# A change to a kernel

A Trainium2 kernel in raw Bass. Each change is traced through the code before it is run; then its result is given, and at the end why.

## The inputs

The reference program's inputs, by name, type and shape:

~~~text
x: float32 [4, 1024, 256]
ctx_1024: float32 [4, 77, 256]
L0_xattn_Wq: float32 [256, 1024]
L0_xattn_bq: float32 [1024]
L0_xattn_Wk: float32 [256, 1024]
L0_xattn_bk: float32 [1024]
L0_xattn_Wv: float32 [256, 1024]
L0_xattn_bv: float32 [1024]
L0_xattn_Wo: float32 [1024, 256]
L0_xattn_bo: float32 [256]
L0_xattn_gamma: float32 [256]
L0_xattn_beta: float32 [256]
L0_ffn_Wg: float32 [256, 32]
L0_ffn_W1: float32 [32, 256, 128]
L0_ffn_W2: float32 [32, 128, 256]
L0_ffn_W3: float32 [32, 256, 128]
L0_ffn_Ws1: float32 [256, 256]
L0_ffn_Ws2: float32 [256, 256]
L0_ffn_Ws3: float32 [256, 256]
~~~

## The kernel

This version passes the check below. Parts that the changes do not touch are left out, as marked.

~~~python
from contextlib import ExitStack
import concourse.bass as bass
# ... lines 3 to 8 stand in the diff
ACT = mybir.ActivationFunctionType
AX = mybir.AxisListType.X
P = 128
BANK = 512
RSQRT_SEED = 0x5F3759DF
NEWTON = 3
RSQRT_OPS = 3 + 3 * NEWTON
def attention_moe_kernel(nc, x, ctx, Wq, bq, Wk, bk, Wv, bv, Wo, bo, gamma, beta,
                         Wg, W1, W2, W3, Ws1, Ws2, Ws3, out):
    B, S, D = x.shape
    SK = ctx.shape[1]
# ... lines 20 to 22 left out
    E, _, H = W1.shape
    HS = Ws1.shape[1]
# ... lines 25 to 31 left out
    HKP = CK * P
    BK = B * SK
    HB = BANK // SK
    SB = -(-NH // HB)
    TG = 4
    GT = TG * P
    NT = T // P
    NG = NT // TG
    CAP = 4 * T * TOPK // E
    REG = CAP + P
    DUMMY = E * REG
    TRASH = DUMMY + P
    ROW = D + 2 * E
# ... lines 45 to 58 stand in the diff
    lists = nc.dram_tensor("expert_lists", [TRASH + P, ROW], F32, kind="Internal").ap()
    xn2T_d = nc.dram_tensor("xn2T_d", [NG, P, KC * GT], F32, kind="Internal").ap()
    x2_d = nc.dram_tensor("x2_d", [T, D], F32, kind="Internal").ap()
    y_d = nc.dram_tensor("y_d", [YROWS, D], F32, kind="Internal").ap()
    with ExitStack() as stack:
        def sb(name, shape, dt=F32, scope=stack):
            return scope.enter_context(nc.sbuf_tensor(name, shape, dt))
        def sem(name):
# ... lines 67 to 72 left out
        A = avo[:, :, 0:KC * HK].rearrange("p b (k n) -> p k b n", k=KC)
        VO = avo[:, :, KC * HK:AVO].rearrange("p b (c n) -> p b c n", c=CK)
# ... lines 75 to 77 left out
        assert KC * HD + TG * D <= a_at and a_at + B * AVO <= E * EW
        ident = sb("ident", [P, P])
        before = sb("before", [P, P], BF16)
# ... lines 81 to 86 left out
        block_m = sb("block_m", [P, 2], I32)
        block_e = sb("block_e", [P, 2], I32)
# ... lines 89 to 128 left out
        sh = sm[:, 1, 0:KC * GT].rearrange("p (k n) -> p k n", k=KC)
        count = sb("count", [P, E])
        fill_at = sb("fill_at", [P, E], I32)
        nblk_i = sb("nblk_i", [P, 2, E], I32)
        nblk = sb("nblk", [P, E])
        upto = sb("upto", [P, E, E])
        blocks_upto = sb("blocks_upto", [P, E])
        past = sb("past", [P, 2, E])
# ... lines 137 to 143 stand in the diff
        ssum = sb("ssum", [P, 2, NH], scope=p1)
        sinv = sb("sinv", [P, 2, NH], scope=p1)
        res = sb("res", [P, TG, D], scope=p1)
        scaled = sb("scaled", [P, TG, D], scope=p1)
        xres = sb("xres", [P, 2, TG, D], scope=p1)
        x2 = sb("x2", [P, 2, TG, D], scope=p1)
        rows = sb("rows", [P, 2, TG, ROW], scope=p1)
        xn2T = sb("xn2T", [P, KC, GT], scope=p1)
# ... lines 152 to 165 left out
        topi = sb("topi", [P, TG, 8], U32, scope=p1)
# ... lines 167 to 172 left out
        base_e = sb("base_e", [P, TG, E], scope=p1)
        slot_e = sb("slot_e", [P, TG, E], scope=p1)
        pairs_e = sb("pairs_e", [P, TG, TOPK, E], scope=p1)
        picked = sb("picked", [P, TG, TOPK, E], scope=p1)
        slotf = sb("slotf", [P, TG, TOPK], scope=p1)
        slot = sb("slot", [P, 2, TG, TOPK], U32, scope=p1)
        nupto = scaled[:, :, :].rearrange("p t d -> p (t d)").rearrange("p (e f) -> p e f", e=E)
        p1.close()
# ... lines 181 to 187 stand in the diff
        base = sb("base", [P, NT, D])
        final_at = RING * TOPK * TG * D
        gate_at = final_at + RING * TG * D
        assert gate_at + 2 * KC * GT <= E * EW
        ysum = big[:, 0:final_at].rearrange("p (i k t d) -> p i k t d", i=RING, k=TOPK, t=TG)
        final = big[:, final_at:gate_at].rearrange("p (i t d) -> p i t d", i=RING, t=TG)
        sg_end = big[:, gate_at:gate_at + KC * GT].rearrange("p (k n) -> p k n", k=KC)
        sh_end = big[:, gate_at + KC * GT:gate_at + 2 * KC * GT].rearrange("p (k n) -> p k n", k=KC)
# ... lines 196 to 198 left out
        def bank(i, n=1):
            return psum[:, i * BANK:(i + n) * BANK]
        scores_ps, pt_ps, o_ps, m_ps = bank(0, 3), bank(3, 3), bank(6), bank(7)
        def head_scores(h0, h1):
            at = h0 // HB * BANK + h0 % HB * SK
            return scores_ps[:, at:at + (h1 - h0) * SK]
        s = {n: sem(n) for n in """consts_raw consts upto_raw upto_ready
# ... lines 206 to 214 left out
            count_psum tab_step fill_ready tab_psum tab_ready
            s_psum s_silu s_gated z_psum z_added
            xbT_psum xbT_sbuf eh_psum eg_ready eh_ready ehT_psum ehT_sbuf yrow_ready eo_psum eo_ready
# ... lines 218 to 223 left out
        ld_x = [sem(f"ld_xblk{i}") for i in range(NX)]
        scattered = [sem(f"scattered{i}") for i in range(NX)]
# ... lines 226 to 230 left out
        def wait(eng, name, n):
            if not isinstance(n, int) or n > 0:
                eng.wait_ge(s[name] if isinstance(name, str) else name, n)
        def counter(eng, name, first, by):
            due = eng.alloc_register(f"due_{name}")
            eng.reg_mov(due, first)
            def wait_due(n):
                if isinstance(n, int):
                    wait(eng, name, n)
                else:
                    eng.wait_ge(s[name], due)
                    eng.reg_add(due, due, by)
# ... lines 243 to 245 left out
        def live(j, p):
            return not isinstance(j, int) or 0 <= 2 * j + p < NG
# ... lines 248 to 253 left out
        def phase1(eng, step):
            for g in range(2):
                for t in range(TG):
                    step(0, g, t)
            with eng.Fori(1, NG // 2) as j:
                for p in range(2):
                    for t in range(TG):
                        step(j, p, t)
# ... lines 262 to 284 stand in the diff
        products += [("k", j) for j in range(HP)]
        products += [("wq", j) for j in range(HP)]
        products += [("v", j) for j in range(HP)]
        products += [("a", d, 2 * j + i) for j in range(HP) for d in range(KC) for i in range(2)]
        for d in range(KC):
            products += [("vo", d, h) for h in range(NH)]
            products += [("voT", d, b, c) for b in range(B) for c in range(0, CK, 4)]
        number = {q: i for i, q in enumerate(products)}
# ... lines 293 to 297 left out
        def p0_moved(eng, *qs):
            for e in ("act", "dve"):
                last = max((moved_by[e].index(q) for q in qs if mover[q] == e), default=None)
                if last is not None:
                    eng.wait_ge(s["p0_" + e], last + 1)
        def p0_bank(q):
            return bank(number[q] % 8)
        def phase0_over(eng):
            eng.wait_ge(s["ln1_ready"], 1)
            eng.wait_ge(s["p0_act"], len(moved_by["act"]))
            eng.wait_ge(s["p0_dve"], len(moved_by["dve"]))
        def phase1_over(eng):
            for p in range(2):
                eng.wait_ge(lists_ready[p], 16 * TG * TOPK * NG // 2)
                eng.wait_ge(x2_stored[p], 16 * NG // 2)
            eng.wait_ge(s["xn2T_stored"], 16 * NG)
            eng.wait_ge(s["weights_ready"], NG)
            eng.wait_ge(s["xnT_sbuf"], NT + 1)
        block = stack.enter_context(nc.Block())
        @block.sync
        def _(sp):
# ... lines 319 to 338 left out
            def load_x(j, p, t):
                sp.dma_start(xin[:, t, :], xt[bass.ds(wrap(num(j, p, t), NT) * P, P), :]).then_inc(ld_xin[t], 16)
# ... lines 341 to 343 left out
            def load_experts(e0, e1, name):
                for k in range(KC):
                    for i, w in enumerate((W1, W3)):
                        at = (2 * k + i) * H
                        sp.dma_start(ew[:, e0:e1, at:at + H], w[e0:e1, k * P:(k + 1) * P, :].rearrange("e p n -> p e n")
# ... lines 349 to 353 left out
            sp.dma_start(lists[DUMMY:DUMMY + P, :], dummy_rows[:, :]).then_inc(s["dummy_filled"], 16)
            phase0_over(sp)
            def step(j, p, t):
# ... lines 357 to 360 left out
                if live(j, p):
                    sp.dma_start(y_d[bass.ds(num(j, p, t) * GT, GT), :].rearrange("(p r) d -> p r d", p=P),
                                 zero[:, :].unsqueeze(1).to_broadcast([P, TG, D])).then_inc(s["zeroed"], 16)
                if t == 2 and live(j, p):
                    wait(sp, "x2_ready", num(*ago(j, p, 1)) * TG)
                    sp.dma_start(xres[:, p, :, :], xt[bass.ds(num(j, p) * GT, GT), :]
                                 .rearrange("(t p) d -> p t d", p=P)).then_inc(ld_xres[p], 16)
                if t == 3 and live(*ago(j, p, 1)):
                    jh, ph = ago(j, p, 1)
                    wait(sp, "x2_ready", (num(jh, ph) + 1) * TG)
                    sp.dma_start(x2_d[bass.ds(num(jh, ph) * GT, GT), :].rearrange("(t p) d -> p t d", p=P),
                                 x2[:, ph, :, :]).then_inc(x2_stored[ph], 16)
                if t == 1 and live(*ago(j, p, 2)):
                    jh, ph = ago(j, p, 2)
                    wait(sp, "xn2T_sbuf", (num(jh, ph) + 1) * 2)
                    sp.dma_start(xn2T_d[bass.ds(num(jh, ph), 1), :, :].rearrange("o p n -> (o p) n"),
# ... lines 377 to 380 left out
            with sp.Fori(1, NG // 2 - 1) as j:
# ... lines 382 to 422 left out
            fill_from = [sp.alloc_register(f"fill{k}") for k in range(E // 4)]
            for e in range(0, E, E // 4):
                sp.reg_load(fill_from, fill_at[0:1, e:e + E // 4])
                for r in fill_from:
                    at = sp.snap(r, min_val=0, max_val=DUMMY - P)
                    sp.dma_start(lists[bass.ds(at, P), :], filler[:, :]).then_inc(s["filled"], 16)
            for g in range(2):
                store_base(g)
                load_x2g(g + 2)
# ... lines 432 to 446 stand in the diff
            for p in range(2):
                sp.wait_ge(base_stored[p], 16 * MID // 2)
            for g in range(MID, NG):
# ... lines 450 to 460 stand in the diff
            def load_y(g):
                wait(sp, "ysum_step", (g - RING + 1) * TOPK)
                for k in range(TOPK):
                    sp.dma_start(ysum[:, g % RING, k, :, :], y_d[g * GT + k * T:(g + 1) * GT + k * T, :]
                                 .rearrange("(t p) d -> p t d", p=P)).then_inc(ld_y[g % RING], 16)
            def store_final(g):
                wait(sp, "ysum_step", (g + 1) * TOPK)
# ... lines 468 to 478 left out
        def _(pool):
            kw = dict(allow_small_or_imprecise_dtypes=True)
            raw = [pool.memset(ident[:, :], 0.0),
# ... lines 482 to 485 left out
                   pool.iota(iota_e[:, :], [[1, E]], base=0, channel_multiplier=0, **kw),
                   pool.iota(region[:, :], [[REG, E]], base=-TRASH, channel_multiplier=-1, **kw),
                   pool.iota(region0[:, :], [[REG, E]], base=0, channel_multiplier=0, **kw),
                   pool.iota(trash_p[:, :], [[0, 1]], base=TRASH, channel_multiplier=1, **kw),
                   pool.iota(block_m[:, :], [[P, 2]], base=0, channel_multiplier=1),
                   pool.iota(block_i[:, :], [[P, 2]], base=0, channel_multiplier=1, **kw),
                   pool.iota(pair[:, :, :], [[P, TG], [T, TOPK]], base=0, channel_multiplier=1, **kw),
                   pool.memset(dummy_rows[:, :], 0.0)]
            for ins in raw:
# ... lines 495 to 502 stand in the diff
                               pattern=[[1, P]], channel_multiplier=-1).then_inc(s["consts_raw"], 1)
            pool.wait_ge(s["consts_raw"], len(raw) + 4)
            pool.memset(zero[:, :], 0.0).then_inc(s["consts"], 1)
            phase0_over(pool)
            pool.memset(upto[:, :, :], 1.0).then_inc(s["upto_raw"], 1)
            pool.wait_ge(s["upto_raw"], 1)
            pool.affine_select(out=upto[:, :, :], in_=upto[:, :, :], compare_op=ALU.is_ge, fill=0.0, base=0,
                               pattern=[[1, E], [-1, E]], channel_multiplier=0).then_inc(s["upto_ready"], 1)
            pool.wait_ge(s["ld_bc"], 32)
            slots_due = counter(pool, "slot_ready", 1, 1)
            def step(j, p, t):
                if live(j, p):
                    wait(pool, "inverted", num(j, p, t) + 1)
                    e3 = sm[:, t % 2, 0:HK].rearrange("p (h k) -> p h k", h=NH)
                    pool.tensor_tensor(e3, e3, sinv[:, t % 2, :].unsqueeze(2).to_broadcast([P, NH, SK]), ALU.mult
                                       ).then_inc(s["probs_ready"], 1)
                if t == 0 and live(*ago(j, p, 1)):
                    jh, ph = ago(j, p, 1)
                    wait(pool, ld_xres[ph], (jh + 1) * 16)
                    pool.tensor_tensor(xres[:, ph, :, :], xres[:, ph, :, :],
                                       beta_b[:, :].unsqueeze(1).to_broadcast([P, TG, D]), ALU.add
                                       ).then_inc(s["xb_ready"], 1)
                if t >= 2 and live(*ago(j, p, 2)):
# ... lines 526 to 531 left out
                    for tt in ((0, 1) if t == 2 else (2, 3)):
                        for k in range(TOPK):
                            pool.indirect_dma_start(
                                out=lists, out_offset=bass.IndirectOffsetOnAxis(ap=slot[:, ph, tt, k:k + 1], axis=0),
                                in_=rows[:, ph, tt, :], in_offset=None).then_inc(lists_ready[ph], 16)
# ... lines 537 to 539 left out
            outputs_due = counter(pool, "eo_ready", NX + 1, 1)
            def scatter_block(i, q):
                wait(pool, "yrow_ready", i * NX + (q + 1))
                outputs_due(i * NX + (q + 1))
                pool.indirect_dma_start(
                    out=y_d, out_offset=bass.IndirectOffsetOnAxis(ap=yrow[:, q:q + 1], axis=0),
                    in_=eo[:, q, :], in_offset=None).then_inc(scattered[q], 16)
            for q in range(NX):
                scatter_block(0, q)
            with pool.Fori(1, TURNS) as i:
                for q in range(NX):
                    scatter_block(i, q)
        def p0_copy(eng, dst, src, bias=None):
            if eng == "act":
                if bias is None:
                    return nc.scalar.activation(dst, src, ACT.Copy)
# ... lines 556 to 558 left out
            return nc.vector.tensor_scalar(dst, src, bias, None, ALU.add)
        def p0_move(e, q):
# ... lines 561 to 566 left out
            if kind == "wq":
                return nc.scalar.activation(wqT[:, q[1], :], src[:, 0:D], ACT.Copy, accum_out=wq_sum[:, q[1]:q[1] + 1])
# ... lines 569 to 578 left out
            if kind == "voT":
                _, d, b, c = q
# ... lines 581 to 585 left out
        def _(act):
# ... lines 587 to 593 left out
            def norm_x(j, p, t):
# ... lines 595 to 597 left out
                nc.scalar.activation(xn[:, t, :], xin[:, t, :], ACT.Identity, scale=ln1g[:, p, t, 0:1],
                                     bias=ln1g[:, p, t, 1:2]).then_inc(s["xn_ready"], 1)
            def move_xnT(j, p, t):
                wait(act, "scores_psum", (num(j, p, t) - 1) * SB)
                wait(act, "xt_psum", num(j, p, t) + 1)
                nc.scalar.activation(xnT[:, t % 2, :, :].rearrange("p k n -> p (k n)"), pt_ps[:, HKP:HKP + D], ACT.Copy
                                     ).then_inc(s["xnT_sbuf"], 1)
            def move_xn2T(jh, ph, half):
# ... lines 606 to 608 left out
                nc.scalar.activation(xn2T[:, :, half * 2 * P:(half + 1) * 2 * P],
                                     m_ps.rearrange("p (k n) -> p k n", k=KC), ACT.Copy).then_inc(s["xn2T_sbuf"], 1)
# ... lines 611 to 615 left out
            def step(j, p, t):
                jh, ph = ago(j, p, 1)
                j2, p2 = ago(j, p, 2)
                if t == 1 and live(j2, p2):
                    wait(act, "slot_e_ready", num(j2, p2))
                    wait(act, "prefix_psum", num(j2, p2) + 1)
                    nc.scalar.activation(pos[:, :, :].rearrange("p t e -> p (t e)"), m_ps[:, 0:TG * E], ACT.Copy
# ... lines 623 to 631 left out
                if live(j, p):
# ... lines 633 to 635 left out
                    for h in range(NH):
                        if h % HB == 0:
                            wait(act, "nmax_ready", n * 2 + (1 if h < 2 * HB else 2))
                        last = nc.scalar.activation(sm[:, t % 2, h * SK:(h + 1) * SK], head_scores(h, h + 1), ACT.Exp,
                                                    bias=nmax[:, t % 2, h:h + 1], accum_out=ssum[:, t % 2, h:h + 1])
                        if h % HB == HB - 1 or h == NH - 1:
                            last.then_inc(s["exped"], 1)
# ... lines 643 to 645 left out
                if live(jm, pm):
                    m = num(jm, pm, tm)
                    for c in range(0, CK, 4):
# ... lines 649 to 651 left out
                        nc.scalar.activation(pT[:, tm % 2, c:c + k, :].rearrange("p c n -> p (c n)"),
                                             pt_ps[:, c * P:(c + k) * P], ACT.Copy).then_inc(s["pT_sbuf"], 1)
# ... lines 654 to 656 left out
                if t == 3 and live(jh, ph):
                    wait(act, "lshifted", num(jh, ph))
                    wait(act, "logits_psum", num(jh, ph) + 1)
                    nc.scalar.activation(logits[:, :, :].rearrange("p t e -> p (t e)"), m_ps[:, 0:TG * E], ACT.Copy
                                         ).then_inc(s["logits_sbuf"], 1)
                if t == 2 and live(jh, ph):
                    for tt in range(TG):
                        wait(act, lists_ready[ph], jh * (16 * TG * TOPK))
                        wait(act, "nmr3_ready", num(jh, ph) + 1)
                        nc.scalar.activation(rows[:, ph, tt, 0:D], x2[:, ph, tt, :], ACT.Identity,
                                             scale=nw3[:, 2, tt:tt + 1], bias=nmr3[:, tt:tt + 1]
# ... lines 668 to 670 left out
            def shared_silu(g, c):
                wait(act, "s_gated", (g - 1) * 2 + (c + 1))
                wait(act, "s_psum", g * 2 + (c + 1))
                nc.scalar.activation((sg if g < MID else sg_end)[:, c, :], bank(c), ACT.Silu).then_inc(s["s_silu"], 1)
            act.wait_ge(s["pt_psum"], NT * 3)
            shared_silu(0, 0)
            shared_silu(0, 1)
            drain(step, 2, TG)
            shared_silu(1, 0)
            drain(step, TG + 1, 2 * TG - 1)
            shared_silu(1, 1)
            for g in range(2, MID):
# ... lines 683 to 698 stand in the diff
        def rsqrt(dve, name, base, var, eps, w):
            def after(i):
                dve.wait_ge(s[name], base + i)
            nc.vector.tensor_scalar(w[:, 0, :], var, eps, None, ALU.add).then_inc(s[name], 1)
            after(1)
            nc.vector.tensor_scalar(w[:, 1, :].bitcast(I32), w[:, 0, :].bitcast(I32), 1, None, ALU.logical_shift_right
                                    ).then_inc(s[name], 1)
            after(2)
            nc.vector.tensor_scalar(w[:, 2, :].bitcast(I32), w[:, 1, :].bitcast(I32), -1.0, float(RSQRT_SEED),
                                    ALU.mult, ALU.add).then_inc(s[name], 1)
            for k in range(NEWTON):
                after(3 + 3 * k)
                nc.vector.tensor_tensor(w[:, 3, :], w[:, 2, :], w[:, 2, :], ALU.mult).then_inc(s[name], 1)
                after(4 + 3 * k)
                nc.vector.scalar_tensor_tensor(w[:, 1, :], w[:, 3, :], -0.5, w[:, 0, :], ALU.mult, ALU.mult
                                               ).then_inc(s[name], 1)
                after(5 + 3 * k)
                nc.vector.scalar_tensor_tensor(w[:, 2, :], w[:, 1, :], 1.5, w[:, 2, :], ALU.add, ALU.mult
                                               ).then_inc(s[name], 1)
        @block.vector
        def _(dve):
# ... lines 720 to 726 left out
            def shift_wq():
                dve.wait_ge(s["p0_act"], moved_by["act"].index(("wq", HP - 1)) + 1)
                dve.wait_ge(s["bq_ready"], 1)
                nc.vector.scalar_tensor_tensor(wq_shift[:, :], wq_sum[:, :], -1.0 / D, bq_d[:, :], ALU.mult, ALU.add
                                               ).then_inc(s["wq_shift_ready"], 1)
                dve.wait_ge(s["wq_shift_ready"], 1)
                for j in range(HP):
                    nc.vector.tensor_scalar(wqT[:, j, :], wqT[:, j, :], wq_shift[:, j:j + 1], None, ALU.add
# ... lines 735 to 737 left out
            for q in products:
                if q[0] == "ctx" and q[1] == B - 1:
                    p0_moved(dve, ("bias",))
                    nc.vector.tensor_scalar(bq_d[:, :], biasT[:, 0:HP], 1.0 / D, None, ALU.mult
                                            ).then_inc(s["bq_ready"], 1)
                    nc.vector.tensor_scalar(bo_h[:, :], biasT[:, 3 * HP:NB], 1.0 / NH, None, ALU.mult
# ... lines 744 to 755 left out
                if q == norm_at:
# ... lines 757 to 761 left out
                    nc.vector.scalar_tensor_tensor(nw1[:, 3, :], mv1[:, :, 0], -1.0, nw1[:, 2, :], ALU.mult, ALU.mult
                                                   ).then_inc(s["ln1_step"], 1)
                    dve.wait_ge(s["ln1_step"], RSQRT_OPS + 2)
                    nc.vector.tensor_scalar(ln1[:, :, 1], nw1[:, 3, :], 1.0, None, ALU.add).then_inc(s["ln1_ready"], 1)
            def group_ln1(j, p):
                wait(dve, "xn_ready", (num(j, p) - 1) * TG)
                nc.vector.tensor_scalar(ln1g[:, p, :, :], ln1[:, bass.ds(wrap(num(j, p), NG) * TG, TG), :], 1.0, None, ALU.mult
# ... lines 769 to 777 left out
            def second_norm(jh, ph):
# ... lines 779 to 782 left out
                for t in range(TG):
                    wait(dve, "mv2_ready", g * TG + (t + 1))
                    wait(dve, "x2_ready", (g - 1) * TG + (t + 1))
                    nc.vector.scalar_tensor_tensor(scaled[:, t, :], res[:, t, :], mv2[:, t, 0:1], gamma_b[:, :],
                                                   ALU.subtract, ALU.mult).then_inc(s["scaled_ready"], 1)
                rsqrt(dve, "ln2_step", g * RSQRT_OPS, mv2[:, :, 1], EPS_ATT, nw2)
            def third_norm(jh, ph):
# ... lines 790 to 792 left out
                for t in range(TG):
# ... lines 794 to 796 left out
                    nc.vector.scalar_tensor_tensor(x2[:, ph, t, :], scaled[:, t, :], nw2[:, 2, t:t + 1],
                                                   xres[:, ph, t, :], ALU.mult, ALU.add).then_inc(s["x2_ready"], 1)
# ... lines 799 to 808 left out
                nc.vector.scalar_tensor_tensor(nmr3[:, :], mv3[:, :, 0], -1.0, nw3[:, 2, :], ALU.mult, ALU.mult
# ... lines 810 to 812 left out
            def shift_logits(jh, ph):
# ... lines 814 to 817 left out
                nc.vector.tensor_tensor(lexp[:, :, :], logits[:, :, :], over_e(lmax[:, :]), ALU.subtract
                                        ).then_inc(s["lshifted"], 1)
            def choose(jh, ph):
                g = num(jh, ph)
                wait(dve, "lexped", g + 1)
                nc.vector.tensor_reduce(lsum[:, :], lexp[:, :, :], AX, ALU.add).then_inc(s["lsum_ready"], 1)
# ... lines 824 to 826 left out
                nc.vector.tensor_tensor(prob[:, :, :], lexp[:, :, :], over_e(linv[:, :]), ALU.mult
# ... lines 828 to 842 left out
                with nc.allow_low_precision(reason="sums of at most one 1"):
                    nc.vector.tensor_reduce(mask[:, :, :], onehot[:, :, :, :].rearrange("p t k e -> p t e k"), AX,
                                            ALU.add).then_inc(s["mask_ready"], 1)
                wait(dve, "mask_ready", g + 1)
                nc.vector.tensor_reduce(gsum[:, :], mask[:, :, :].rearrange("p t e -> p e t"), AX, ALU.add
                                        ).then_inc(s["gsum_ready"], 1)
                wait(dve, "pair_ready", g)
                nc.vector.tensor_tensor(pairs_e[:, :, :, :].rearrange("p t k e -> p (t k) e"),
                                        onehot[:, :, :, :].rearrange("p t k e -> p (t k) e"),
                                        pair[:, :, :].rearrange("p t k -> p (t k)").unsqueeze(2)
                                        .to_broadcast([P, TG * TOPK, E]), ALU.mult).then_inc(s["pairs_e_ready"], 1)
                wait(dve, "prefix_psum", g)
                wait(dve, "gsum_ready", g + 1)
                nc.vector.tensor_tensor(before_sum[:, 1 - ph, :], before_sum[:, ph, :], gsum[:, :], ALU.add
                                        ).then_inc(s["earlier_ready"], 1)
                wait(dve, "pairs_e_ready", g + 1)
# ... lines 859 to 865 stand in the diff
                                        ).then_inc(s["weights_ready"], 1)
            def place(jh, ph):
                g = num(jh, ph)
                wait(dve, "pos_sbuf", g + 1)
                nc.vector.tensor_scalar(valid[:, :, :], pos[:, :, :], float(CAP), None, ALU.is_lt
                                        ).then_inc(s["valid_ready"], 1)
                nc.vector.tensor_tensor(base_e[:, :, :], pos[:, :, :],
                                        region[:, :].unsqueeze(1).to_broadcast([P, TG, E]), ALU.add
                                        ).then_inc(s["base_ready"], 1)
                wait(dve, "base_ready", g + 1)
                nc.vector.tensor_tensor(slot_e[:, :, :], base_e[:, :, :], valid[:, :, :], ALU.mult
                                        ).then_inc(s["slot_e_ready"], 1)
                wait(dve, "slot_e_ready", g + 1)
                nc.vector.tensor_tensor(picked[:, :, :, :], onehot[:, :, :, :],
                                        slot_e[:, :, :].unsqueeze(2).to_broadcast([P, TG, TOPK, E]), ALU.mult
                                        ).then_inc(s["picked_ready"], 1)
                wait(dve, "picked_ready", g + 1)
                nc.vector.tensor_reduce(slotf[:, :, :], picked[:, :, :, :], AX, ALU.add).then_inc(s["slotf_ready"], 1)
                wait(dve, "slotf_ready", g + 1)
                nc.vector.tensor_scalar(slot[:, ph, :, :], slotf[:, :, :], trash_p[:, 0:1], None, ALU.add
                                        ).then_inc(s["slot_ready"], 1)
            def step(j, p, t):
# ... lines 888 to 910 left out
                if live(jm, pm):
# ... lines 912 to 914 left out
                    nc.vector.tensor_tensor(res[:, tm, :], o_ps[:, 0:D], xn[:, tm, :], ALU.add
# ... lines 916 to 926 left out
            def shared_gate(g, c):
# ... lines 928 to 930 left out
                nc.vector.tensor_tensor(sh_out[:, c, :], sg_in[:, c, :], bank(2 + c), ALU.mult).then_inc(s["s_gated"], 1)
            def add_shared(g):
                if g < MID:
                    wait(dve, ld_x2g[g % 2], g // 2 * 16 + 16)
                for half in range(2):
                    wait(dve, "z_psum", g * 2 + (half + 1))
                    to = x2g[g % 2][:, 2 * half:2 * half + 2, :] if g < MID else base[:, g * TG + 2 * half:g * TG + 2 * half + 2, :]
                    to = to.rearrange("p t d -> p (t d)")
                    nc.vector.tensor_tensor(to, to, bank(4 + half), ALU.add).then_inc(s["z_added"], 1)
            dve.wait_ge(s["pt_psum"], NT * 3)
            shared_gate(0, 0)
            shared_gate(0, 1)
            drain(step, 3, TG)
            shared_gate(1, 0)
            add_shared(0)
            drain(step, TG + 1, 2 * TG - 1)
            tab_ops = [0]
            def tab_op(ins):
# ... lines 949 to 955 stand in the diff
            tab_op(nc.vector.tensor_scalar(nblk_i[:, 0, :], count[:, :], float(P - 1), None, ALU.add))
            tab_op(nc.vector.tensor_scalar(nblk_i[:, 1, :], nblk_i[:, 0, :], P.bit_length() - 1, None,
                                           ALU.logical_shift_right))
            tab_op(nc.vector.tensor_copy(nblk[:, :], nblk_i[:, 1, :]))
            dve.wait_ge(s["upto_ready"], 1)
            tab_op(nc.vector.tensor_tensor(nupto[:, :, :], upto[:, :, :],
                                           nblk[:, :].unsqueeze(1).to_broadcast([P, E, E]), ALU.mult))
            tab_op(nc.vector.tensor_reduce(blocks_upto[:, :], nupto[:, :, :], AX, ALU.add))
            tab_op(nc.vector.tensor_tensor(past[:, :, :], blocks_upto[:, :].unsqueeze(1).to_broadcast([P, 2, E]),
                                           block_i[:, :].unsqueeze(2).to_broadcast([P, 2, E]), ALU.is_le))
            tab_op(nc.vector.tensor_tensor(pastn[:, :, :], past[:, :, :],
                                           nblk[:, :].unsqueeze(1).to_broadcast([P, 2, E]), ALU.mult))
            expert, first, at, row, row1, past_end, turn_e, turned = (tabw[:, i, :] for i in range(8))
            tab_op(nc.vector.tensor_reduce(expert, past[:, :, :], AX, ALU.add))
            tab_op(nc.vector.tensor_reduce(first, pastn[:, :, :], AX, ALU.add))
            tab_op(nc.vector.tensor_tensor(at, block_i[:, :], first, ALU.subtract))
            tab_op(nc.vector.tensor_scalar(row, expert, float(REG), None, ALU.mult))
            tab_op(nc.vector.scalar_tensor_tensor(row1, at, float(P), row, ALU.mult, ALU.add))
            tab_op(nc.vector.tensor_scalar(tabf[:, :, 0], row1, float(DUMMY), None, ALU.min))
            tab_op(nc.vector.tensor_scalar(tabf[:, :, 1], expert, float(E - 1), None, ALU.min))
            tab_op(nc.vector.tensor_scalar(past_end, expert, float(E), None, ALU.is_ge))
# ... lines 977 to 1015 stand in the diff
                flat = "p t d -> p (t d)"
                for k in range(TOPK):
                    if k:
                        wait(dve, "ysum_step", g * TOPK + k)
                    if k == TOPK - 1:
                        wait(dve, stored[p], g // RING * 16)
                    out_sb = ysum[:, p, k, :, :] if k < TOPK - 1 else final[:, p, :, :]
                    so_far = ysum[:, p, k - 1, :, :] if k else base[:, g * TG:(g + 1) * TG, :]
                    nc.vector.tensor_tensor(out_sb.rearrange(flat), ysum[:, p, k, :, :].rearrange(flat),
                                            so_far.rearrange(flat), ALU.add).then_inc(s["ysum_step"], 1)
# ... lines 1026 to 1036 left out
        def _(pe):
            mm = nc.tensor.matmul
            def transpose(out, in_):
                n = in_.shape[0]
                return nc.tensor.transpose(out, in_, ident[0:n, 0:n])
            def product(q):
# ... lines 1043 to 1046 left out
                if kind == "ctx":
                    pe.wait_ge(s["ld_ctx"], 16)
                    for k in range(KC):
                        last = transpose(ps[:, k * SK:(k + 1) * SK], ctx_sb[:, q[1], k * P:(k + 1) * P])
                    return last
                if kind == "wq":
                    pe.wait_ge(s["ld_wq"], 16)
                    for k in range(KC):
                        last = transpose(ps[:, k * P:(k + 1) * P], wq_sb[:, k, q[1] * P:(q[1] + 1) * P])
                    return last
                if kind in "kv":
# ... lines 1058 to 1060 left out
                    for k in range(KC):
                        last = mm(ps[:, 0:BK], w_sb[:, k, q[1] * P:(q[1] + 1) * P], ctxT[:, k, :], start=k == 0,
                                  stop=k == KC - 1)
                    return last
                if kind == "a":
                    _, d, h = q
# ... lines 1067 to 1071 left out
                if kind == "vo":
                    _, d, h = q
# ... lines 1074 to 1078 left out
                _, d, b, c = q
                pe.wait_ge(s["voT_padded"], 1)
                p0_moved(pe, *[("vo", d, h) for h in range(NH)])
                for i in range(min(4, CK - c)):
                    last = transpose(ps[:, i * P:(i + 1) * P], voT[:, b, (c + i) * P:(c + i + 1) * P])
                return last
# ... lines 1085 to 1092 left out
            def transpose_x(j, p, t):
                wait(pe, "xn_ready", num(j, p, t) + 1)
                for k in range(KC):
                    last = transpose(pt_ps[:, HKP + k * P:HKP + (k + 1) * P], xn[:, t, k * P:(k + 1) * P])
                return last
# ... lines 1098 to 1100 left out
            def step(j, p, t):
                n = num(j, p, t)
                b = batch(j, p)
                if live(j, p):
                    wait(pe, "xnT_sbuf", n + 1)
                    for c in range(SB):
# ... lines 1107 to 1109 left out
                        for k in range(KC):
                            last = mm(head_scores(h0, h1), xnT[:, t % 2, k, :], A[:, k, bass.ds(b, 1), cols],
                                      start=k == 0, stop=k == KC - 1)
                        last.then_inc(s["scores_psum"], 1)
                jh, ph = ago(j, p, 1)
                j2, p2 = ago(j, p, 2)
                def transpose_rows(jr, pr, half):
                    for tt in range(2):
                        for k in range(KC):
                            last = transpose(m_ps[:, (k * 2 + tt) * P:(k * 2 + tt + 1) * P],
                                             rows[:, pr, half * 2 + tt, k * P:(k + 1) * P])
                    last.then_inc(s["xn2T_psum"], 1)
                if t == 1 and live(j2, p2):
# ... lines 1123 to 1125 left out
                    for tt in range(TG):
# ... lines 1127 to 1130 left out
                        last = mm(counts, onesb[:, :], before_sum[:, p2, :], start=False, stop=True)
                    last.then_inc(s["prefix_psum"], 1)
# ... lines 1133 to 1142 left out
                if live(jo, po):
                    m = num(jo, po, to)
                    wait(pe, "res_ready", m)
                    for c in range(CK):
                        if c % 4 == 0:
                            wait(pe, "pT_sbuf", m * 3 + (c // 4 + 1))
                        last = mm(o_ps[:, 0:D], pT[:, to % 2, c, :], VO[:, bass.ds(batch(jo, po), 1), c, :],
                                  start=c == 0, stop=c == CK - 1)
                    last.then_inc(s["out_psum"], 1)
# ... lines 1152 to 1155 left out
                if live(jm, pm):
                    m = num(jm, pm, tm)
                    wait(pe, "pT_sbuf", m * 3)
                    wait(pe, "xnT_sbuf", min(m + 3, NT + 1) if isinstance(m, int) else m + 3)
                    wait(pe, "probs_ready", m + 1)
                    for c in range(CK):
                        last = transpose(pt_ps[:, c * P:(c + 1) * P], sm[:, tm % 2, c * P:(c + 1) * P])
                        if c % 4 == 3 or c == CK - 1:
                            last.then_inc(s["pt_psum"], 1)
                if t == 3 and live(jh, ph):
                    wait(pe, "xn2T_sbuf", num(jh, ph) * 2 + 2)
                    for tt in range(TG):
                        for k in range(KC):
                            last = mm(m_ps[:, tt * E:(tt + 1) * E], xn2T[:, k, tt * P:(tt + 1) * P], wg[:, k, :],
                                      start=k == 0, stop=k == KC - 1)
                    last.then_inc(s["logits_psum"], 1)
# ... lines 1172 to 1176 left out
            def s_up(g, c):
# ... lines 1178 to 1183 left out
                for n in range(2):
                    for k in range(KC):
                        last = mm(bank(2 * n + c), ws13[:, k, n * HS + c * P:n * HS + (c + 1) * P], xT[:, k, :],
                                  start=k == 0, stop=k == KC - 1)
                last.then_inc(s["s_psum"], 1)
            def s_down(g):
                wait(pe, "s_gated", g * 2 + 2)
                hT = sh if g < MID else sh_end
                for t in range(TG):
                    if t % 2 == 0:
                        wait(pe, "z_added", (g - 1) * 2 + (t // 2 + 1))
                    for c in range(KC):
                        last = mm(bank(4 + t // 2)[:, t % 2 * D:(t % 2 + 1) * D], hT[:, c, t * P:(t + 1) * P],
                                  ws2[:, c, :], start=c == 0, stop=c == KC - 1)
                    if t % 2:
                        last.then_inc(s["z_psum"], 1)
# ... lines 1200 to 1212 left out
            pe.wait_ge(s["res_ready"], NT)
            pe.wait_ge(s["tab_step"], TAB_OPS)
            for n in range(2):
                size = min(P, BLOCKS - n * P)
                last = transpose(o_ps[0:3, n * P:n * P + size], tabf[0:size, n, :])
            last.then_inc(s["tab_psum"], 1)
            s_up(3, 0)
            s_down(2)
# ... lines 1221 to 1256 stand in the diff
                if g + 1 < NG:
                    s_up(g + 1, 0)
                s_down(g)
                if g + 1 < NG:
                    s_up(g + 1, 1)
TAB_OPS = 21
_INS = ["x", "ctx_1024"] + ["L0_xattn_" + n for n in ("Wq", "bq", "Wk", "bk", "Wv", "bv", "Wo", "bo", "gamma", "beta")] \
    + ["L0_ffn_" + n for n in ("Wg", "W1", "W2", "W3", "Ws1", "Ws2", "Ws3")]
# ... lines 1265 to 1280 left out
~~~

## The check

Each version is built for the chip and then run in the instruction-level simulator with its race detector on. The run must end, and the outputs must be finite and agree with the reference within bounds. A version can fail by a data race, a semaphore race, a deadlock, NaN or inf, wrong values, a read of memory that it has not written, or a refusal by the build. The simulator fills memory that was never written with NaN and refuses most reads of bytes that still belong to an earlier tile.

## Change 1, to the kernel above

~~~diff
--- before.py
+++ after.py
@@ -3,6 +3,7 @@
 from concourse import mybir
 F32 = mybir.dt.float32
 BF16 = mybir.dt.bfloat16
+U8 = mybir.dt.uint8
 I32 = mybir.dt.int32
 U32 = mybir.dt.uint32
 ALU = mybir.AluOpType
@@ -45,14 +46,18 @@
     Y_AT, W_AT = D, D + E
     NX = 8
     BLOCKS = -(-((T * TOPK + E * (P - 1)) // P) // NX) * NX
-    LAG = 3
+    AT_UP, AT_HT, LAG = 1, 3, 4
+    NH4 = 4
     TURNS = BLOCKS // NX
+    PACK = 4
+    PE_TURN, ACT_TURN = 40, 16
     YPAIRS = TOPK * T
     YROWS = YPAIRS + 2 * E * P
     EW = 3 * D
     EARLY = 5
     MID = NG // 2
     RING = 4
+    assert BLOCKS % PE_TURN == 0 and PE_TURN % NX == 0 and BLOCKS % ACT_TURN == 0 and LAG <= PACK and E <= 256
     assert YPAIRS == NT * GT and NG == 2 * B and KC == 2 and HS == 2 * P and H == P and SB == 3 and BLOCKS <= 2 * P and TG * D == E * E and P % E == 0 and E & (E - 1) == 0
     xt = x.rearrange("b s d -> (b s) d")
     ot = out.rearrange("b s d -> (b s) d")
@@ -137,7 +142,8 @@
         pastn = sb("pastn", [P, 2, E])
         tabw = sb("tabw", [P, 8, 2])
         tabf = sb("tabf", [P, 2, 3])
-        tab = sb("tab", [3, LAG + BLOCKS + NX], I32)
+        tab = sb("tab", [3, BLOCKS], I32)
+        tabp = sb("tabp", [3, (PACK + BLOCKS) // PACK], I32)
         p1 = ExitStack()
         xnT = sb("xnT", [P, 2, KC, P], scope=p1)
         nmax = sb("nmax", [P, 2, NH], scope=p1)
@@ -181,7 +187,7 @@
         xblk = sb("xblk", [P, NX, ROW])
         xbT = sb("xbT", [P, 2, KC, P])
         eg = sb("eg", [P, 2, H])
-        eh = sb("eh", [P, 2, H])
+        eh = sb("eh", [P, NH4, H])
         ehT = sb("ehT", [P, 2, P])
         eo = sm[:, :, :].rearrange("p i n -> p (i n)")[:, 0:NX * D].rearrange("p (q d) -> p q d", q=NX)
         yrow = sb("yrow", [P, NX], U32)
@@ -262,23 +268,31 @@
         def drain(step, first, last):
             for n in range(first, last + 1):
                 step(NG // 2, n // TG, n % TG)
-        def turns(eng, stages, order, load_turn=None):
+        def turns(eng, stages, order, n, load_turn=None):
             def turn(i, qs, skip):
                 of_turn = load_turn(i) if load_turn else None
                 for q in qs:
                     for lag in order:
                         if not skip(q, lag):
-                            stages[lag](i + (q - lag) // NX, (q - lag) % NX, of_turn and of_turn(q, lag))
-            turn(0, range(NX), lambda q, lag: q < lag)
-            with eng.Fori(1, TURNS) as i:
-                turn(i, range(NX), lambda q, lag: False)
-            turn(TURNS, range(LAG), lambda q, lag: q >= lag)
-        def table(eng, name, row, n, max_val):
-            regs = [eng.alloc_register(f"{name}{k}") for k in range(n)]
+                            stages[lag]((i + (q - lag) // n) * n + (q - lag) % n, (q - lag) % n,
+                                        of_turn and of_turn(q - lag))
+            turn(0, range(n), lambda q, lag: q < lag)
+            with eng.Fori(1, BLOCKS // n) as i:
+                turn(i, range(n), lambda q, lag: False)
+            turn(BLOCKS // n, range(LAG), lambda q, lag: q >= lag)
+        def packed_table(eng, name, row, n):
+            words = 1 + n // PACK
+            regs = [eng.alloc_register(f"{name}{k}") for k in range(words)]
             def load_turn(i):
-                eng.reg_load(regs, tab[row:row + 1, bass.ds(i * NX, n)])
-                values = [eng.snap(r, min_val=0, max_val=max_val) for r in regs]
-                return lambda q, lag: values[q - lag + LAG] if q - lag + LAG < n else None
+                used = words if not isinstance(i, int) or i < BLOCKS // n else 1
+                eng.reg_load(regs[:used], tabp[row:row + 1, bass.ds(i * (n // PACK), used)])
+                values = [eng.snap(r, min_val=0, max_val=2 ** 31 - 1) for r in regs[:used]]
+                def of_block(q):
+                    w, byte = (q + PACK) // PACK, (q + PACK) % PACK
+                    if w >= used:
+                        return None
+                    return ((values[w] >> (8 * byte)) & (E - 1)).with_bounds(min_val=0, max_val=E - 1)
+                return of_block
             return load_turn
         products = [("bias",)]
         products += [("ctx", b) for b in range(B)]
@@ -432,15 +446,15 @@
             sp.wait_ge(s["filled"], 16 * E)
             sp.wait_ge(s["dummy_filled"], 16)
             sp.wait_ge(s["tab_ready"], 1)
-            rows_of = table(sp, "first_row", 0, LAG + NX, DUMMY)
-            def load_turn(i, of_turn):
+            first_row = [sp.alloc_register(f"first_row{q}") for q in range(NX)]
+            def load_turn(i):
+                sp.reg_load(first_row, tab[0:1, bass.ds(i * NX, NX)])
                 for q in range(NX):
-                    wait(sp, "xbT_psum", (i - 1) * NX + (q + 1))
-                    wait(sp, "yrow_ready", (i - 1) * NX + (q + 1))
-                    wait(sp, "eh_ready", (i - 1) * NX + (q + 1))
-                    sp.dma_start(xblk[:, q, :], lists[bass.ds(of_turn(q, 0), P), :]).then_inc(ld_x[q], 16)
+                    at = sp.snap(first_row[q], min_val=0, max_val=DUMMY)
+                    wait(sp, "eo_ready", (i - 1) * NX + (q + 1))
+                    sp.dma_start(xblk[:, q, :], lists[bass.ds(at, P), :]).then_inc(ld_x[q], 16)
             phase1_over(sp)
-            load_turn(0, rows_of(0))
+            load_turn(0)
             for g in range(2, MID):
                 store_base(g)
             sp.wait_ge(s["s_psum"], 2 * MID)
@@ -450,11 +464,11 @@
                 sp.dma_start(xg_end[g - MID], xn2T_d[g:g + 1, :, :].rearrange("o p (k n) -> (o p) k n", k=KC)
                              ).then_inc(ld_xg_end, 16)
             with sp.Fori(1, NG + 1) as i:
-                load_turn(i, rows_of(i))
+                load_turn(i)
                 sp.dma_start(base[:, bass.ds((i - 1) * TG, TG), :], x2_d[bass.ds((i - 1) * GT, GT), :]
                              .rearrange("(t p) d -> p t d", p=P)).then_inc(s["ld_base"], 16)
             with sp.Fori(NG + 1, TURNS) as i:
-                load_turn(i, rows_of(i))
+                load_turn(i)
             sp.wait_ge(s["eo_psum"], BLOCKS)
             for q in range(NX):
                 sp.wait_ge(scattered[q], 16 * TURNS)
@@ -495,8 +509,7 @@
                 ins.then_inc(s["consts_raw"], 1)
             pool.wait_ge(s["consts_raw"], len(raw))
             for rows_sb, at in ((filler, YPAIRS), (dummy_rows, YPAIRS + E * P)):
-                pool.iota(rows_sb[:, Y_AT:W_AT].bitcast(I32), [[P, E]], base=at, channel_multiplier=1
-                          ).then_inc(s["consts_raw"], 1)
+                pool.iota(rows_sb[:, Y_AT:W_AT], [[P, E]], base=at, channel_multiplier=1, **kw).then_inc(s["consts_raw"], 1)
             pool.affine_select(out=ident[:, :], in_=ident[:, :], compare_op=ALU.not_equal, fill=1.0, base=0,
                                pattern=[[-1, P]], channel_multiplier=1).then_inc(s["consts_raw"], 1)
             pool.affine_select(out=before[:, :], in_=before[:, :], compare_op=ALU.is_gt, fill=0.0, base=0,
@@ -683,16 +696,20 @@
                 for c in range(KC):
                     shared_silu(g, c)
             phase1_over(act)
-            def silu(i, q, _):
-                b = i * NX + q
+            act.wait_ge(s["tab_ready"], 2)
+            def silu(b, q, _):
                 wait(act, "eh_ready", b - 1)
                 wait(act, "eh_psum", b + 1)
                 nc.scalar.activation(eg[:, q % 2, :], bank(2 + q % 2)[:, 0:H], ACT.Silu).then_inc(s["eg_ready"], 1)
-            def move_eo(i, q, _):
-                wait(act, scattered[q], i * 16)
-                wait(act, "eo_psum", i * NX + (q + 1))
-                nc.scalar.activation(eo[:, q, :], bank(6 + q % 2)[:, 0:D], ACT.Copy).then_inc(s["eo_ready"], 1)
-            turns(act, {1: silu, LAG: move_eo}, (1, LAG))
+            def move_eo(b, q, e):
+                x = q % NX
+                wait(act, scattered[x], (b - x) * (16 // NX))
+                nc.scalar.activation(yrow[:, x:x + 1], xblk[:, x, bass.ds(e + Y_AT, 1)], ACT.Copy
+                                     ).then_inc(s["yrow_ready"], 1)
+                wait(act, "eo_psum", b + 1)
+                nc.scalar.activation(eo[:, x, :], bank(6 + q % 2)[:, 0:D], ACT.Copy,
+                                     scale=xblk[:, x, bass.ds(e + W_AT, 1)]).then_inc(s["eo_ready"], 1)
+            turns(act, {AT_UP: silu, LAG: move_eo}, (AT_UP, LAG), ACT_TURN, packed_table(act, "column", 2, ACT_TURN))
             for g in range(MID, NG):
                 for c in range(KC):
                     shared_silu(g, c)
@@ -859,7 +876,7 @@
                 nc.vector.tensor_scalar(pair[:, :, :], pair[:, :, :], float(GT), None, ALU.add).then_inc(s["pair_ready"], 1)
                 wait(dve, lists_ready[ph], jh * (16 * TG * TOPK))
                 with nc.allow_low_precision(reason="whole numbers, sums of one of them and zeros"):
-                    nc.vector.tensor_reduce(rows[:, ph, :, Y_AT:W_AT].bitcast(I32),
+                    nc.vector.tensor_reduce(rows[:, ph, :, Y_AT:W_AT],
                                             pairs_e[:, :, :, :].rearrange("p t k e -> p t e k"), AX, ALU.add
                                             ).then_inc(s["rows_of_y_ready"], 1)
                 nc.vector.tensor_tensor(rows[:, ph, :, W_AT:ROW], prob[:, :, :], mask[:, :, :], ALU.mult
@@ -949,7 +966,7 @@
                 ins.then_inc(s["tab_step"], 1)
                 tab_ops[0] += 1
                 dve.wait_ge(s["tab_step"], tab_ops[0])
-            tab_op(nc.vector.memset(tab[:, :], 0))
+            tab_op(nc.vector.memset(tabp[:, :], 0))
             dve.wait_ge(s["count_psum"], 1)
             tab_op(nc.vector.tensor_scalar(count[:, :], m_ps[:, 0:E], float(CAP), None, ALU.min))
             nc.vector.tensor_tensor(fill_at[:, :], count[:, :], region0[:, :], ALU.add).then_inc(s["fill_ready"], 1)
@@ -977,39 +994,35 @@
             tab_op(nc.vector.tensor_scalar(block_e[:, :], block_m[:, :], E - 1, None, ALU.bitwise_and))
             tab_op(nc.vector.tensor_copy(turn_e, block_e[:, :]))
             tab_op(nc.vector.tensor_tensor(turned, past_end, turn_e, ALU.mult))
-            tab_op(nc.vector.scalar_tensor_tensor(tabf[:, :, 2], tabf[:, :, 1], float(D), turned, ALU.add, ALU.subtract))
+            tab_op(nc.vector.tensor_tensor(tabf[:, :, 2], tabf[:, :, 1], turned, ALU.subtract))
             shared_gate(1, 1)
             add_shared(1)
             shared_gate(2, 0)
             shared_gate(2, 1)
             dve.wait_ge(s["tab_psum"], 1)
-            nc.vector.tensor_copy(tab[:, LAG:LAG + BLOCKS], o_ps[0:3, 0:BLOCKS]).then_inc(s["tab_ready"], 1)
+            nc.vector.tensor_copy(tab[:, :], o_ps[0:3, 0:BLOCKS]).then_inc(s["tab_ready"], 1)
+            nc.vector.tensor_copy(tabp[:, :].bitcast(U8)[:, PACK:PACK + BLOCKS], o_ps[0:3, 0:BLOCKS]
+                                  ).then_inc(s["tab_ready"], 1)
             add_shared(2)
             shared_gate(3, 0)
             shared_gate(3, 1)
             add_shared(3)
             phase1_over(dve)
-            def move_xbT(i, q, col):
-                b = i * NX + q
+            def move_xbT(b, q, _):
                 wait(dve, "eh_psum", b - 1)
-                wait(dve, scattered[q], i * 16)
                 wait(dve, "xbT_psum", b + 1)
                 nc.vector.tensor_copy(xbT[:, q % 2, :, :].rearrange("p k n -> p (k n)"), bank(q % 2)[:, 0:D]
                                       ).then_inc(s["xbT_sbuf"], 1)
-                nc.vector.tensor_copy(yrow[:, q:q + 1], xblk[:, q, bass.ds(col, 1)].bitcast(U32)
-                                      ).then_inc(s["yrow_ready"], 1)
-            def gate(i, q, col):
-                b = i * NX + q
-                wait(dve, "ehT_psum", b - 1)
+            def gate(b, q, _):
+                wait(dve, "ehT_psum", b + (1 - NH4))
                 wait(dve, "eg_ready", b + 1)
-                nc.vector.scalar_tensor_tensor(eh[:, q % 2, :], eg[:, q % 2, :], xblk[:, q, bass.ds(col + (W_AT - Y_AT), 1)],
-                                               bank(2 + q % 2)[:, H:2 * H], ALU.mult, ALU.mult).then_inc(s["eh_ready"], 1)
-            def move_ehT(i, q, _):
-                b = i * NX + q
+                nc.vector.tensor_tensor(eh[:, q % NH4, :], eg[:, q % 2, :], bank(2 + q % 2)[:, H:2 * H], ALU.mult
+                                        ).then_inc(s["eh_ready"], 1)
+            def move_ehT(b, q, _):
                 wait(dve, "eo_psum", b - 1)
                 wait(dve, "ehT_psum", b + 1)
                 nc.vector.tensor_copy(ehT[:, q % 2, :], bank(4 + q % 2)[:, 0:P]).then_inc(s["ehT_sbuf"], 1)
-            turns(dve, {0: move_xbT, 1: gate, 2: move_ehT}, (0, 2, 1), table(dve, "y_col", 2, LAG + NX, W_AT - 1))
+            turns(dve, {0: move_xbT, AT_UP: gate, AT_HT: move_ehT}, (0, AT_HT, AT_UP), NX)
             def sum_group(g):
                 p = g % RING
                 wait(dve, ld_y[p], (g // RING + 1) * 16 * TOPK)
@@ -1221,36 +1234,33 @@
             s_up(3, 1)
             s_down(3)
             pe.wait_ge(s["weights"], 16 * (2 * KC + 1) * (TG + 2))
-            pe.wait_ge(s["tab_ready"], 1)
+            pe.wait_ge(s["tab_ready"], 2)
             pe.wait_ge(s["z_added"], 2 * MID)
-            def block_T(i, q, _):
-                b = i * NX + q
+            def block_T(b, q, _):
+                x = q % NX
                 wait(pe, "xbT_sbuf", b - 1)
-                wait(pe, ld_x[q], (i + 1) * 16)
+                wait(pe, ld_x[x], (b - x) * (16 // NX) + 16)
                 for k in range(KC):
-                    last = transpose(bank(q % 2)[:, k * P:(k + 1) * P], xblk[:, q, k * P:(k + 1) * P])
+                    last = transpose(bank(q % 2)[:, k * P:(k + 1) * P], xblk[:, x, k * P:(k + 1) * P])
                 last.then_inc(s["xbT_psum"], 1)
-            def block_up(i, q, e):
-                b = i * NX + q
+            def block_up(b, q, e):
                 wait(pe, "eh_ready", b - 1)
                 wait(pe, "xbT_sbuf", b + 1)
                 for k in range(KC):
                     last = mm(bank(2 + q % 2)[:, 0:2 * H], xbT[:, q % 2, k, :],
                               ew[:, bass.ds(e, 1), k * 2 * H:(k + 1) * 2 * H], start=k == 0, stop=k == KC - 1)
                 last.then_inc(s["eh_psum"], 1)
-            def block_hT(i, q, _):
-                b = i * NX + q
+            def block_hT(b, q, _):
                 wait(pe, "ehT_sbuf", b - 1)
                 wait(pe, "eh_ready", b + 1)
-                transpose(bank(4 + q % 2)[:, 0:P], eh[:, q % 2, :]).then_inc(s["ehT_psum"], 1)
-            def block_down(i, q, e):
-                b = i * NX + q
+                transpose(bank(4 + q % 2)[:, 0:P], eh[:, q % NH4, :]).then_inc(s["ehT_psum"], 1)
+            def block_down(b, q, e):
                 wait(pe, "eo_ready", b - 1)
                 wait(pe, "ehT_sbuf", b + 1)
                 mm(bank(6 + q % 2)[:, 0:D], ehT[:, q % 2, :], ew[:, bass.ds(e, 1), 2 * D:3 * D], start=True, stop=True
                    ).then_inc(s["eo_psum"], 1)
-            turns(pe, {0: block_T, 1: block_up, 2: block_hT, LAG: block_down}, (0, 1, 2, LAG),
-                  table(pe, "expert", 1, LAG + NX, E - 1))
+            turns(pe, {0: block_T, AT_UP: block_up, AT_HT: block_hT, LAG: block_down}, (0, AT_UP, AT_HT, LAG), PE_TURN,
+                  packed_table(pe, "expert", 1, PE_TURN))
             s_up(MID, 0)
             s_up(MID, 1)
             for g in range(MID, NG):
~~~

### Trace

1. The hunks in order.
 - `U8` is added.
 - Constants: `AT_UP, AT_HT, LAG = 1, 3, 4`, `NH4`, `PACK`, `PE_TURN`, `ACT_TURN`, and an assert.
 - `tab` shrinks to BLOCKS columns; `tabp` is new.
 - `eh` goes from 2 slots to 4.
 - `turns` takes a turn length `n` and passes the block number b; `table` becomes `packed_table`.
 - SP: the load turn reads `tab` row 0 directly and waits only on `eo_ready`.
 - Pool: the iota writes float row numbers.
 - ACT: `move_eo` also writes `yrow` and applies the weight as `scale`.
 - DVE: the Y columns are float, `tabp` is zeroed, `tabf[2]` loses `+ D`, a byte copy follows, `yrow` and the weight leave DVE, and gate's `ehT_psum` wait changes.
 - PE: `tab_ready` 2, new lags, turns of 40.

2. Sizes. KC = 2 gives D = 256. `TG * D == E * E` gives E = 32. `YPAIRS == NT * GT` gives TOPK = 4, and `NG == 2 * B` gives T = 1024B. `shared_silu` and `add_shared` for groups 0..3 fit MID = 4, so B = 4 and T = 4096. Then (16384 + 4064)//128 = 159, so BLOCKS = 160 and TURNS = 20. The assert holds: 160 % 40 = 0, 40 % 8 = 0, 160 % 16 = 0.

3. Is the packed index right? `tabp` has 41 words, or 164 bytes, and block b sits at byte 4 + b. PE turn i reads 11 words from word 10i, so block 40i + r is at local byte r + 4, which is what `(q + PACK) // PACK` and `% PACK` pick. The smallest argument is 0 - 4 = -4, word 0 byte 0, block 40i - 4. The last Fori trip, i = 3, reads words 30..40. The tail, i = 4, reads one word, 40, holding blocks 156..159, and asks only for q - lag in -4..-1. For ACT, i = 10 reads word 40 likewise. Every index is inside.

4. Who writes those bytes? `memset(tabp)` covers all words and is waited on by `tab_op`. The copy to `[:, PACK:PACK + BLOCKS]` fills bytes 4..163. Both readers wait for `tab_ready` 2, and SP reads only `tab`, which is complete at 1. Row 0 holds first rows up to 69632, which do not fit a byte, but no `packed_table` call names row 0. Rows 1 and 2 stay within 0..31, so the words are positive and `& (E - 1)` loses nothing.

5. Column values. `tabf[:, :, 2]` is min(expert, 31) - turned, with turned at most 31 and nonzero only where `past_end` is 1, where min(expert, 31) is 31, hence 0..31. ACT adds `Y_AT` or `W_AT`; formerly the value held D and the gate added `W_AT - Y_AT`. The same columns result.

6. Are all Y writers and readers float now? The filler and dummy iota, the `tensor_reduce`, and the ACT copy into U32 `yrow` agree. Row numbers reach 16384 + 8192 - 1, exact in fp32. The pool already gets U32 indices through a converting write from float in `place`. The Trainium skill does not speak of integer outputs on ScalarE in particular, so a little risk remains.

7. Does moving the weight alter the result? The down product is linear per row, and row p of `eo` is the same token as row p of `xblk`, so `scale=xblk[:, x, ...]` after it equals the old factor before it. The ScalarE page says scale may be a per-partition pointer operand. The dynamic offset form was used for a DVE scalar before.

8. Is the load of block b ordered before ACT's `yrow` read? It precedes `wait(act, "eo_psum", b + 1)`. The order `(AT_UP, LAG)` puts silu(b + 3) first, which waits `eh_psum` ≥ b + 4. PE issued block_T(b) earlier, after its `ld_x` wait, and matmuls complete in program order. At step 4: silu(3), then move_eo(0). In the tail, q = 0 runs silu(159) with `eh_psum` 160, and move_eo(156..159) follow. This read is ordered by the silu, not by a wait of its own.

9. Is `xblk` free when SP reloads it? Dropped waits: `xbT_psum`, `yrow_ready`, `eh_ready`. For i = 1, q = 0 SP waits `eo_ready` ≥ 1, which follows down(0), hence T(0) done. The `yrow` copy precedes the `eo` activation on ScalarE, whose queue is strict FIFO by the PSUM page; the exp loop's single increment per group likewise covers its earlier members. DVE no longer reads `xblk`.

10. `yrow` and `eo` reuse: `scattered[x]` ≥ (b - x)·2. b = 8 gives 16, one earlier scatter of slot 0; b = 159, x = 7 gives 304, nineteen scatters. Both writes follow that wait. Pool waits on both `yrow_ready` and `eo_ready`. PE `ld_x` at b = 8 needs 32, two loads; correct.

11. Slots and banks. Each of 8, 16 and 40 is even, and 8 and 40 are multiples of 4, so `q % 2` and `q % NH4` agree across engines. gate(4) rewrites `eh` slot 0 after `ehT_psum` ≥ 1, so hT(0) has read it. Bank 2 + q%2: up(b) waits until gate(b - 2) ended; silu and gate read the same bank, but gate waits `eg_ready`, so they do not collide. Banks 4/5 wait for `ehT_sbuf` b - 1, banks 6/7 for `eo_ready` b - 1. `xbT`, `eg` and `ehT` keep two-slot waits, now in b.

12. Can the new lags lock? At PE step s: T(s) needs the load of s, which needs eo(s - 8). up(s - 1) needs move_xbT(s - 1), first in DVE step s - 1. hT(s - 3) needs gate(s - 3), DVE step s - 2. down(s - 4) needs move_ehT(s - 4), DVE step s - 1, which needs hT(s - 4) from PE step s - 1. gate(s - 2), DVE step s - 1, needs silu(s - 2), which needs up(s - 2) and gate(s - 4). ACT move_eo(s - 4) needs down(s - 4) and the scatter of s - 12, whose inputs are long ready. Every dependence points back, so no cycle closes.

13. The table's neighbours. SP's first turn has i = 0, so its waits are skipped; i = 19 reads `tab` columns 152..159. The `tab_op` count is unchanged: one memset replaced, one last op replaced. PE's `tab_ready` 2 also covers the second read of `o_ps` before down(0) writes bank 6.

14. Space and registers. `eh` grows by 1024 bytes and the tables by about 120; the total cannot be formed. PE loads 11 words, as many registers as the old table had (3 + 8). How shifts, masks and `with_bounds` lower into registers is builder behaviour that cannot be settled here.

15. Weighing: no fault follows from the printed lines. The riskiest new access is ACT's early `yrow` read of `xblk`, closed by silu(b + 3)'s `wait(act, "eh_psum", b + 1)`. Next in risk is a build refusal of the forms in steps 6, 7 and 14. The expectation is a pass.

Verdict before the run: it passes the check (chance of passing: 77 in 100).

### Result

The version passed the check. It also gave the right result on a Trainium2 chip.

## Why change 1 passed

A near version failed with a data race:

~~~text
RaceCondition: Single-core race (core 0)
WRITE(xblk) without proper synchronization with prior op READ(xblk) which is Activation instruction #827, but this WRITE is only synchronized with Activation instructions through #826. The current op is SDMA packets on HWDGE queue of SP (qSPDynamicHW) engines 0,1,2,3,4,5,6,7,8,9,10,11,12,13,14,15 (#202 on engine 0).
Prior Instruction I-2585 : ACT Activation out=[dt.uint32@yrow_set:[[8, 128], [1, 1]]] in=[dt.float32@xblk_set:R[Activation_tmp_2583][[2560, 128], [1, 1]], 0, 1, 0] func=ActivationFunctionType.Copy  update:S[yrow_ready]++1
[cut]
~~~

From that version to this one:

~~~diff
--- before.py
+++ after.py
@@ -705,9 +705,9 @@
                 x = q % NX
                 wait(act, scattered[x], (b - x) * (16 // NX))
+                nc.scalar.activation(yrow[:, x:x + 1], xblk[:, x, bass.ds(e + Y_AT, 1)], ACT.Copy
+                                     ).then_inc(s["yrow_ready"], 1)
                 wait(act, "eo_psum", b + 1)
                 nc.scalar.activation(eo[:, x, :], bank(6 + q % 2)[:, 0:D], ACT.Copy,
                                      scale=xblk[:, x, bass.ds(e + W_AT, 1)]).then_inc(s["eo_ready"], 1)
-                nc.scalar.activation(yrow[:, x:x + 1], xblk[:, x, bass.ds(e + Y_AT, 1)], ACT.Copy
-                                     ).then_inc(s["yrow_ready"], 1)
             turns(act, {AT_UP: silu, LAG: move_eo}, (AT_UP, LAG), ACT_TURN, packed_table(act, "column", 2, ACT_TURN))
             for g in range(MID, NG):
~~~

The risk is SP's reload of `xblk`. The change drops three waits there (`xbT_psum`, `yrow_ready`, `eh_ready`) and puts one new wait in their place: `wait(sp, "eo_ready", (i - 1) * NX + (q + 1))`. That wait must cover every reader of the slot.

PE's transposes are covered because `eo_ready` follows `eo_psum`. DVE no longer reads `xblk`. ACT now reads it twice per block, in the copy to `yrow` and through `scale=xblk[:, x, bass.ds(e + W_AT, 1)]`. The copy stands before the `eo` activation that carries `.then_inc(s["eo_ready"], 1)`, so its read precedes the increment in ACT's queue.

In the near version the copy stood after that activation. The message names it: I-2585, the ACT write of `yrow_set` from `xblk_set`, is Activation #827, while SP's WRITE(xblk) "is only synchronized with Activation instructions through #826". #826 is likely the `eo` activation. I-2585 does update `yrow_ready`, but the new SP wait no longer looks at it.

The deciding rule comes from the message: a semaphore orders the waiter after the queue only up to the incrementing instruction. The Trainium skill's PSUM page supports the order inside ACT: the ScalarE queue is strict FIFO.

The trace in hindsight. The forecast was right. Step 9 decided it: "The `yrow` copy precedes the `eo` activation on ScalarE" is exactly the order that the near version lacked. Step 15 named the opposite edge as riskiest, the load before the copy; the near run failed on the reload after it, which step 9 had closed.

Recounted: 160 blocks, 41 words, 11 registers, 304 for the last scatter wait, 120 table bytes.

Step 2 rests on the left-out definition of KC. Steps 6 and 14 left open ScalarE's U32 output, the register shifts and masks, and the space; the build, the check and the chip run settle these for this version.

To carry over. When several waits before a buffer's reload are cut to one semaphore, list every remaining reader and check that each is ordered before the increment. On a FIFO engine, a read placed after the incrementing instruction is not covered.
